# A change to a kernel

A Trainium2 kernel in raw Bass for eight cores. Each change is traced through the code before it is run; then its result is given, and at the end why.

## The kernel

This version passes the check below. Parts that the changes do not touch are left out, as marked.

~~~python
from contextlib import ExitStack
import concourse.bass as bass
from concourse import mybir
F32 = mybir.dt.float32
F32R = mybir.dt.float32r
ALU = mybir.AluOpType
ACT = mybir.ActivationFunctionType
CORES = 8
P = 128
EPS = 1e-5
DMA = 16
TAPS = 4
NS = 16
# ... lines 14 to 32 left out
ACT_AT = {"split_hi 5": 2.5, "split_hi 6": 3, "split_down 0": 8.36, "split_down 1": 9, "split_hi 7": 9.39,
# ... lines 34 to 36 left out
POOL_AT = {"rsqrt 1 0": -0.89, "rsqrt 2 0": 4.11, "first 0": 5.5, "second 0": 7.25, "first 1": 9.11,
           "second 1": 11, "first 2": 14.5, "second 2": 15.74, "split_lo 5": 15.74, "first 3": 15.74,
           "split_lo 6": 15.74, "split_lo 7": 15.74, "split_down 0": 15.741, "residuals": 15.742,
           "rsqrt 1 1": 15.743, "split_down 1": 15.75, "split_down 2": 15.753, "split_down 3": 15.9,
           "split_down 4": 15.91, "rsqrt 2 1": 15.99, "split_down 5": 15.99, "split_down 6": 15.99,
           "split_down 7": 15.99}
def placed(table, start, end):
# ... lines 44 to 50 stand in the diff
    DI = win.shape[1] // 2
    NT = DI // P
    WIDE = NT * L
    FT = FF // P
    PAIRS = NE * FT // 2
# ... lines 56 to 61 stand in the diff
    NR = NS // 4
    TOTAL = NCH * NS
    SPLITS = range(PAIRS - 2, NCH * PAIRS - 2)
    assert DM == P and NT == 2 and NCH == 2 and NJ == 2 and WIDE == 512
    with ExitStack() as ctx:
        def sb(name, shape, dt=F32):
            return ctx.enter_context(nc.sbuf_tensor(name, shape, dt))
        def bank(name):
            return ctx.enter_context(nc.psum_tensor(name, [P, 512], F32))
        def sem(name):
            return ctx.enter_context(nc.semaphore(name))
        par = sb("par", [P, PACKED])
        a_neg = sb("a_neg", [P, NT, NS])
# ... lines 75 to 83 stand in the diff
        b2_rows = sb("b2_rows", [P, DM])
        w_stage = sb("w_stage", [P, STAGE_RING, 2, FF])
        w_hi = sb("w_hi", [P, NE, 2, FF], F32R)
        w_lo = sb("w_lo", [P, NE, 2, FF], F32R)
        w_down = sb("w_down", [P, NE, FF])
        ident = sb("ident", [P, P])
        ident_r = sb("ident_r", [P, P], F32R)
        diag_d = sb("diag_d", [P, NT, P])
        idle = sb("idle", [P, 256], mybir.dt.bfloat16)
        pick = sb("pick", [XP, BC])
        pick_r = sb("pick_r", [XP, BC], F32R)
        minus_half = sb("minus_half", [P, NJ])
        xf = sb("xf", [P, NCH, NJ, DM])
        xb = sb("xb", [P, NCH, NJ, DM])
        xn = sb("xn", [P, NCH, NJ, DM])
        xnT = sb("xnT", [P, NCH, TAPS - 1 + L])
        xc = sb("xc", [P, NCH, WIDE])
        sz = sb("sz", [P, NCH, WIDE])
# ... lines 102 to 108 stand in the diff
            dA = scans_only.enter_context(nc.sbuf_tensor("dA", [P, DA_RING, NT, L], F32))
            w = scans_only.enter_context(nc.sbuf_tensor("w", [P, W_RING, WIDE], F32))
        wd_hi = sb("wd_hi", [P, NE, FF], F32R)
        wd_lo = sb("wd_lo", [P, NE, FF], F32R)
        hm_hi = sb("hm_hi", [P, 2, 2 * L], F32R)
        hm_lo = sb("hm_lo", [P, 2, 2 * L], F32R)
# ... lines 115 to 121 stand in the diff
        hT = sb("hT", [P, L])
        fh = wconv
        x_hi = sb("x_hi", [P, NCH, L], F32R)
        x_lo = sb("x_lo", [P, NCH, L], F32R)
        sg = sb("sg", [P, 2, 2 * L])
# ... lines 127 to 129 left out
        stats = sb("stats", [P, 4, NCH, NJ, 6])
        mv = sb("mv", [P, 4, NCH, NJ, 2])
        ve = sb("ve", [P, 4, NCH, NJ])
        rstd = sb("rstd", [P, 4, NCH, NJ])
        ps_g = [bank("ps_g0"), bank("ps_g1")]
        ps_u = [bank("ps_u0"), bank("ps_u1")]
        ps_m = bank("ps_m")
        ps_b = bank("ps_b")
        ps_c = bank("ps_c")
# ... lines 139 to 146 stand in the diff
        bc_stored, stored = sem("bc_stored"), sem("stored")
        b_loaded = [sem(f"b_loaded{r}") for r in range(B_RING)]
# ... lines 149 to 155 stand in the diff
        ln_var = [sem(f"ln_var{k}") for k in range(4)]
        ln_rstd = [sem(f"ln_rstd{k}") for k in range(4)]
        ln_done = [sem(f"ln_done{k}") for k in range(4)]
        turned = [sem(f"turned{k}") for k in range(4)]
        xnT_ready, conv_done, z_done, xc_ready, sz_ready = (
            sem("xnT_ready"), sem("conv_done"), sem("z_done"), sem("xc_ready"), sem("sz_ready"))
        xproj_done, bc_hi, bc_ready, dt_done = sem("xproj_done"), sem("bc_hi"), sem("bc_ready"), sem("dt_done")
        dt_ready, u_ready = sem("dt_ready"), sem("u_ready")
        b_spread, b_copied, bc_rows, c_spread = sem("b_spread"), sem("b_copied"), sem("bc_rows"), sem("c_spread")
        w_first, dA_ready, w_ready, scanned, read_out, y_summed, dx_added, first_added, second_added, quad_added = (
            sem("w_first"), sem("dA_ready"), sem("w_ready"), sem("scanned"), sem("read_out"), sem("y_summed"), sem("dx_added"),
            sem("first_added"), [sem("second_added_pool"), sem("second_added_dve")], sem("quad_added"))
        y2_ready, out_done, x1_ready, xs_ready, hT_ready, xs1_ready = (
            sem("y2_ready"), sem("out_done"), sem("x1_ready"), sem("xs_ready"), sem("hT_ready"), sem("xs1_ready"))
        ffn1_done, fh_ready, ffn2_done, x2_ready = sem("ffn1_done"), sem("fh_ready"), sem("ffn2_done"), sem("x2_ready")
        x_hi_ready, x_lo_ready = sem("x_hi_ready"), sem("x_lo_ready")
        gates_full, ups_full, silu_ready, hm_ready, hm_hi_ready, hm_lo_ready, down_done = (
            sem("gates_full"), sem("ups_full"), sem("silu_ready"), sem("hm_ready"), sem("hm_hi_ready"),
            sem("hm_lo_ready"), sem("down_done"))
        yT_ready, res_ready = sem("yT_ready"), sem("res_ready")
        def col(name, k=0):
            return par[:, PACK[name][0] + k:PACK[name][0] + k + 1]
        def tile(t):
            return slice(t * L, (t + 1) * L)
        def blk(j):
            return slice(j * P, (j + 1) * P)
        def split_turn(e):
            return (e - SPLITS.start // 2) % NE
        def slot(c, n):
            return hc[:, (n + c * (n // 4)) % HC_RING, :]
        def since(eng, s, value):
            if value > 0:
                eng.wait_ge(s, value)
        def twice(a):
            return a.unsqueeze(1).to_broadcast([P, NT, L])
        def both(a):
            return a.rearrange("p (t l) -> p t l", t=NT)
        block = ctx.enter_context(nc.Block())
        @block.sync
        def _(sp):
            def load_expert(e):
                since(sp, w_hi_made, e - STAGE_RING + 1)
                since(sp, w_lo_made, e - STAGE_RING + 1)
                slot = w_stage[:, e % STAGE_RING, :, :]
                done = stage_loaded[e % STAGE_RING]
                sp.dma_start(slot[:, 0, :], wg[e, :, :]).then_inc(done, DMA)
                sp.dma_start(slot[:, 1, :], wu[e, :, :]).then_inc(done, DMA)
            def load_down(e):
                sp.dma_start(w_down[:, e, :].rearrange("p (k d) -> p k d", d=DM),
                             wd[e, :, :].rearrange("(k p) d -> p k d", p=P)).then_inc(wd_loaded[e], DMA)
            def store_bc(c):
                sp.wait_ge(bc_rows, c + 1)
                sp.dma_start(bc_dram[c, :, :], bc_raw[:, :]).then_inc(bc_stored, DMA)
                sp.wait_ge(bc_stored, DMA * (c + 1))
            def load_b(c, q):
                g = c * NQ + q
                since(sp, w_ready, 2 * (g - B_RING) + 1)
                sp.dma_start(b_rep[:, g % B_RING, :].rearrange("p (i l) -> p i l", i=2),
                             bc_dram[c, 2 * q:2 * q + 2, :].unsqueeze(0).to_broadcast([P, 2, L])
                             ).then_inc(b_loaded[g % B_RING], DMA)
            def load_c(q):
                since(sp, read_out, NS + 2 * (q - C_RING + 1) if q >= C_RING else 0)
                sp.dma_start(c_rep[:, q % C_RING, :].rearrange("p (i l) -> p i l", i=2),
                             bc_dram[1, NS + 2 * q:NS + 2 * q + 2, :].unsqueeze(0).to_broadcast([P, 2, L])
                             ).then_inc(c_loaded[q % C_RING], DMA)
# ... lines 221 to 244 stand in the diff
            for q in range(NQ):
                load_b(1, q)
                load_c(q)
                if q == NQ - 3:
                    load_expert(6)
                    load_expert(7)
            for c in range(NCH):
                store(c)
            sp.wait_ge(stored, DMA * NCH)
        @block.tensor
        def _(pe):
            mm = nc.tensor.matmul
            def turn(k, c, dst, src):
                for j in range(NJ):
                    last = nc.tensor.transpose(dst[:, blk(j)], src[:, blk(j)], ident[:, :])
                last.then_inc(turned[k], 1)
            def wake(times, dst):
                pe.wait_ge(zeroed, 1)
                for _ in range(times):
                    mm(dst[:, 0:256], idle[:, 0:P], idle[:, :], start=True, stop=True)
            def turn1(c):
                pe.wait_ge(ln_done[0], c + 1)
                pe.wait_ge(ident_made, 1)
                turn(0, c, ps_g[c], xn[:, c, :, :].rearrange("p j d -> p (j d)"))
            def conv(c, t):
                if t == 0:
                    pe.wait_ge(xnT_ready, c + 1)
                since(pe, xc_ready, NT * (c - 1) + t + 1)
                for k in range(TAPS):
                    pe.wait_ge(wconv_made, k + 1)
                    last = mm(ps_u[t][:, 0:L], wconv[:, k, blk(t)], xnT[:, c, k:k + L],
                              start=(k == 0), stop=(k == TAPS - 1))
# ... lines 277 to 283 stand in the diff
                last.then_inc(z_done, 1)
# ... lines 285 to 302 stand in the diff
                              start=True, stop=True)
                last.then_inc(s, 1)
            def spread_b():
                pe.wait_ge(bc_ready, 1)
                spread(ps_b, 0, 0, b_spread)
# ... lines 308 to 314 stand in the diff
                if q == 0:
                    pe.wait_ge(dt_ready, NT)
                    pe.wait_ge(diag_made, NT)
                    for t in range(NT):
                        mm(ps_y[:, tile(t)], diag_d[:, t, :], xc[:, 0, tile(t)], start=(t == 0), stop=False)
                for n in (2 * q, 2 * q + 1):
                    pe.wait_ge(read_out, n + 1)
                    mm(ps_y[:, :], ident[:, :], slot(0, n), start=False, stop=n == NS - 1).then_inc(y_summed, 1)
            def sum_quad(r):
# ... lines 324 to 326 left out
                mm(ps_y[:, :], ident[:, :], slot(1, 4 * r), start=(r == 0), stop=(r == NR - 1)).then_inc(y_summed, 1)
            def add_in(a, dst):
                for j in range(NJ):
                    mm(dst[:, blk(j)], ident[:, :], a[:, j, :], start=(j == 0), stop=False)
            def out_proj(c, dst):
# ... lines 332 to 334 left out
                pe.wait_ge(tailw_loaded, 3 * DMA)
                for j in range(NJ):
                    for t in range(NT):
                        last = mm(dst[:, blk(j)], y2[:, t * L + j * P:t * L + (j + 1) * P], wout_sb[:, t, :],
                                  start=(c == 1 and j == 0 and t == 0), stop=(j == NJ - 1 and t == NT - 1))
                last.then_inc(out_done, 1)
            def turn23(k, c, dst):
                pe.wait_ge(ln_done[k], c + 1)
                turn(k, c, dst, xn[:, c, :, :].rearrange("p j d -> p (j d)"))
            def ffn1(c, f, dst):
                if f == 0:
                    pe.wait_ge(hT_ready, c + 1)
                mm(dst[:, 0:L], w1_sb[:, blk(f)], hT[:, :], start=True, stop=True).then_inc(ffn1_done, 1)
            def ffn2(c, f, dst):
                pe.wait_ge(fh_ready, FFT * c + f + 1)
                for j in range(NJ):
                    last = mm(dst[:, blk(j)], fh[:, f, blk(j)], w2_sb[:, f, :], start=(c == 1 and f == 0 and j == 0),
                              stop=(f == FFT - 1 and j == NJ - 1))
                if f == FFT - 1:
                    last.then_inc(ffn2_done, 1)
            def up(c, p):
                g, (e, half) = c * PAIRS + p, divmod(p, 2)
                pe.wait_ge(w_lo_made, e + 1)
                pe.wait_ge(w_hi_made, e + 1)
                if p == 0:
                    pe.wait_ge(x_hi_ready, c + 1)
                since(pe, hm_ready, g - 1)
                for part, dst, s in ((0, ps_g[p % 2], gates_full), (1, ps_u[p % 2], ups_full)):
                    for i in range(2):
                        f = blk(2 * half + i)
                        mm(dst[:, tile(i)], w_lo[:, e, part, f], x_hi[:, c, :], start=True, stop=False)
                        mm(dst[:, tile(i)], w_hi[:, e, part, f], x_hi[:, c, :], start=False, stop=False)
                        if p == 0 and part == 0 and i == 0:
                            pe.wait_ge(x_lo_ready, c + 1)
                        last = mm(dst[:, tile(i)], w_hi[:, e, part, f], x_lo[:, c, :], start=False, stop=True)
                    last.then_inc(s, 1)
            def down(c, p):
                g, (e, half) = c * PAIRS + p, divmod(p, 2)
                acc = ps_m[:, 0:L]
                if p == 0:
                    if c == 0:
                        pe.wait_ge(bc_ready, NCH)
# ... lines 377 to 387 left out
                for i in range(2):
                    f, t, stop = blk(2 * half + i), tile(i), g in (PAIRS - 1, SPLITS.stop - 1) and i == 1
                    if split:
                        mm(acc, wd_hi[:, e, f], hm_hi[:, p % 2, t], start=False, stop=False)
                        mm(acc, wd_hi[:, e, f], hm_lo[:, p % 2, t], start=False, stop=False)
                        last = mm(acc, wd_lo[:, e, f], hm_hi[:, p % 2, t], start=False, stop=stop)
                    else:
                        last = mm(acc, w_down[:, e, f], hm[:, p % 2, t], start=False, stop=stop)
                last.then_inc(down_done, 1)
            def down_turned(p, dst):
# ... lines 398 to 400 left out
                e, half = divmod(p, 2)
                pe.wait_ge(wd_loaded[e], DMA)
                for i in range(2):
                    for j in range(NJ):
                        last = mm(dst[:, blk(j)], hm[:, p % 2, i * L + j * P:i * L + (j + 1) * P],
                                  w_down[:, e, blk(2 * half + i)], start=(p == PAIRS - 2 and i == 0 and j == 0),
                                  stop=(p == PAIRS - 1 and i == 1 and j == NJ - 1))
                last.then_inc(down_done, 1)
            def add_turned(dst):
                pe.wait_ge(yT_ready, NCH)
                for j in range(NJ):
                    mm(dst[:, blk(j)], yT[:, blk(j)], ident[:, :], start=False, stop=False)
            def turn4(c, dst):
                pe.wait_ge(yT_ready, c + 1)
                turn(3, c, dst, yT)
# ... lines 416 to 428 stand in the diff
            z(0)
            z(1)
            spread_c(1)
            for q in range(NQ):
                sum_y(q)
                if q + 2 < NQ:
                    spread_c(q + 2)
# ... lines 436 to 442 stand in the diff
            pe.wait_ge(dt_ready, NT * NCH)
            turn23(1, 0, ps_u[0])
            pe.wait_ge(xs_ready, 1)
            add_in(xs[:, 0, :].rearrange("p (j d) -> p j d", d=DM), ps_g[0])
            wake(3, ps_m)
            for f, dst in enumerate((ps_g[1], ps_u[1], ps_m)):
                ffn1(0, f, dst)
# ... lines 450 to 453 left out
            wake(20, ps_m)
            turn23(2, 0, ps_g[1])
            wake(7, ps_m)
# ... lines 457 to 480 left out
            down_turned(PAIRS - 1, ps_b)
        @block.scalar
        def _(act):
            fn = nc.scalar.activation
            def evac1(c):
                act.wait_ge(turned[0], c + 1)
                act.wait_ge(par_loaded, DMA)
                fn(xnT[:, c, TAPS - 1:], ps_g[c][:, 0:L], ACT.Identity, scale=col("g1"), bias=col("b1")).then_inc(xnT_ready, 1)
            def silu_x(c, t):
                act.wait_ge(conv_done, NT * c + t + 1)
                fn(xc[:, c, tile(t)], ps_u[t][:, 0:L], ACT.Silu, bias=col("conv_b", t)).then_inc(xc_ready, 1)
            def silu_z(c):
                act.wait_ge(z_done, c + 1)
# ... lines 494 to 501 stand in the diff
                g = c * NS + n
# ... lines 503 to 521 stand in the diff
            def relu(c, f, src):
                act.wait_ge(ffn1_done, FFT * c + f + 1)
                since(act, ffn2_done, c)
                fn(fh[:, f, :], src[:, 0:L], ACT.Relu, bias=col("ffn_b1", f)).then_inc(fh_ready, 1)
            def split_x(c, src):
                act.wait_ge(turned[2], c + 1)
                fn(x_hi[:, c, :], src[:, 0:L], ACT.Copy).then_inc(x_hi_ready, 1)
            def split_hi(e):
                act.wait_ge(stage_loaded[e % STAGE_RING], 2 * DMA * (e // STAGE_RING + 1))
                fn(w_hi[:, e, :, :], w_stage[:, e % STAGE_RING, :, :], ACT.Copy).then_inc(w_hi_made, 1)
            def split_down(k):
                e = (SPLITS.start // 2 + k) % NE
                act.wait_ge(scanned, TOTAL)
                act.wait_ge(wd_loaded[e], DMA)
                fn(wd_hi[:, e, :], w_down[:, e, :], ACT.Copy).then_inc(wd_hi_made, 1)
            def silu(c, p):
                g = c * PAIRS + p
                act.wait_ge(gates_full, g + 1)
                since(act, hm_ready, g - 1)
                fn(sg[:, p % 2, :], ps_g[p % 2][:, :], ACT.Silu).then_inc(silu_ready, 1)
            def hm_high(g):
                act.wait_ge(hm_ready, g + 1)
                if g - 2 in SPLITS:
                    act.wait_ge(down_done, g - 1)
                    act.wait_ge(hm_lo_ready, g - 1 - SPLITS.start)
                fn(hm_hi[:, g % 2, :], hm[:, g % 2, :], ACT.Copy).then_inc(hm_hi_ready, 1)
            def take_sum(c):
# ... lines 549 to 570 stand in the diff
                        silu_x(1, t)
# ... lines 572 to 579 stand in the diff
            for n in range(NS):
                exps(1, n)
            nc.scalar.preload_act_table_set("silu_and_others")
            for g in range(NCH * PAIRS):
# ... lines 584 to 587 left out
                for name, numbers in placed(ACT_AT, g, g + 1):
                    if name == "split_hi":
                        split_hi(*numbers)
# ... lines 591 to 602 left out
        def _(dve):
            tt, ts, stt = nc.vector.tensor_tensor, nc.vector.tensor_scalar, nc.vector.scalar_tensor_tensor
            def ln_stats(k, c, src):
                for j in range(NJ):
                    last = nc.vector.bn_stats(stats[:, k, c, j, :], src[:, blk(j)])
                last.then_inc(ln_steps[k], 1)
                dve.wait_ge(ln_steps[k], 2 * c + 1)
                for j in range(NJ):
                    last = nc.vector.bn_aggr(mv[:, k, c, j, :], stats[:, k, c, j, :])
                last.then_inc(ln_steps[k], 1)
                dve.wait_ge(ln_steps[k], 2 * c + 2)
                ts(ve[:, k, c, :], mv[:, k, c, :, 1], EPS, None, ALU.add).then_inc(ln_var[k], 1)
            def ln_norm(k, c, dst, src):
                dve.wait_ge(ln_rstd[k], c + 1)
                for j in range(NJ):
                    last = ts(dst[:, j, :], src[:, blk(j)], mv[:, k, c, j, 0:1], rstd[:, k, c, j:j + 1],
                              ALU.subtract, ALU.mult)
                return last
# ... lines 621 to 625 left out
            def evac1(c):
                dve.wait_ge(turned[0], c + 1)
                dve.wait_ge(par_loaded, DMA)
                ts(xnT[:, c, TAPS - 1:], ps_g[c][:, 0:L], col("g1"), col("b1"), ALU.mult, ALU.add).then_inc(xnT_ready, 1)
            def norm1_end(c):
# ... lines 631 to 656 stand in the diff
                dve.wait_ge(dA_ready, g + 1)
                dve.wait_ge(*((w_ready, g) if g else (w_first, 1)))
                since(dve, read_out, g - H_RING + 1)
                nc.vector.tensor_tensor_scan(h[:, g % H_RING, :], dA[:, g % DA_RING, :, :].rearrange("p t l -> p (t l)"),
                                             w[:, g % W_RING, :], 0.0, ALU.mult, ALU.add).then_inc(scanned, 1)
            def read(c, n):
# ... lines 663 to 682 left out
                tt(both(slot(c, n)), both(h[:, g % H_RING, :]), twice(c_pair[:, tile(n % 2)]), ALU.mult).then_inc(read_out, 1)
# ... lines 684 to 689 left out
            def add_quad(r):
                dve.wait_ge(first_added, r + 1)
                if r == NR - 1:
                    dve.wait_ge(read_out, TOTAL)
                    tt(slot(1, 4 * r + 2), slot(1, 4 * r + 2), slot(1, 4 * r + 3), ALU.add).then_inc(second_added[1], 1)
# ... lines 695 to 697 left out
                tt(slot(1, 4 * r), slot(1, 4 * r), slot(1, 4 * r + 2), ALU.add).then_inc(quad_added, 1)
            def gate(c):
# ... lines 700 to 702 left out
                if c:
                    for t in range(NT):
                        stt(y2[:, tile(t)], xc[:, c, tile(t)], col("D", t), ps_y[:, tile(t)], ALU.mult, ALU.add).then_inc(dx_added, 1)
                    dve.wait_ge(dx_added, NT)
                tt(y2[:, :], y2[:, :] if c else ps_y[:, :], sz[:, c, :], ALU.mult).then_inc(y2_ready, 1)
            def norm2(c, src):
                dve.wait_ge(out_done, c + 1)
                if c:
                    tt(x1[:, :], flat(c), src[:, 0:L], ALU.add).then_inc(x1_ready, 1)
# ... lines 712 to 717 left out
            def residuals(src):
                dve.wait_ge(xb_ready, 1)
                tt(xs[:, 0, :], xb[:, 0, :, :].rearrange("p j d -> p (j d)"), src[:, 0:L], ALU.add).then_inc(xs_ready, 1)
            def norm3(c, src):
                dve.wait_ge(ffn2_done, c + 1)
                if c:
                    dve.wait_ge(xs1_ready, 1)
                    tt(x1[:, :], xs[:, c, :], src[:, 0:L], ALU.add).then_inc(x2_ready, 1)
# ... lines 726 to 731 left out
            def evac2(c, src):
                dve.wait_ge(turned[1], c + 1)
                ts(hT[:, :], src[:, 0:L], col("g2"), col("b2"), ALU.mult, ALU.add).then_inc(hT_ready, 1)
            def relu(c, f, src):
                dve.wait_ge(ffn1_done, FFT * c + f + 1)
                ts(fh[:, f, :], src[:, 0:L], col("ffn_b1", f), 0.0, ALU.add, ALU.max).then_inc(fh_ready, 1)
            def split_hi(e):
                dve.wait_ge(stage_loaded[e % STAGE_RING], 2 * DMA * (e // STAGE_RING + 1))
                nc.vector.tensor_copy(w_hi[:, e, :, :], w_stage[:, e % STAGE_RING, :, :]).then_inc(w_hi_made, 1)
            def high_x(c, src):
                dve.wait_ge(turned[2], c + 1)
                nc.vector.tensor_copy(x_hi[:, c, :], src[:, 0:L]).then_inc(x_hi_ready, 1)
            def split_x(c, src):
                dve.wait_ge(x_hi_ready, c + 1)
                tt(x_lo[:, c, :], src[:, 0:L], x_hi[:, c, :].bitcast(F32), ALU.subtract).then_inc(x_lo_ready, 1)
            def times(c, p):
# ... lines 748 to 752 left out
                else:
                    since(dve, down_done, g - 1)
                tt(hm[:, p % 2, :], sg[:, p % 2, :], ps_u[p % 2][:, :], ALU.mult).then_inc(hm_ready, 1)
            def hm_low(g):
# ... lines 757 to 759 left out
                tt(hm_lo[:, g % 2, :], hm[:, g % 2, :], hm_hi[:, g % 2, :].bitcast(F32), ALU.subtract).then_inc(hm_lo_ready, 1)
            def norm4(c, src):
                if c == 0:
                    dve.wait_ge(turned[3], 1)
                else:
                    dve.wait_ge(down_done, NCH * PAIRS)
                ln_stats(3, c, src[:, 0:L])
# ... lines 767 to 796 stand in the diff
                for name, numbers in placed(DVE_AT, start, end):
                    if name == "scan":
                        scan(1, *numbers)
# ... lines 800 to 805 left out
                    if name == "norm2":
                        norm2(1, ps_b)
# ... lines 808 to 838 left out
            for g in range(NCH * PAIRS):
# ... lines 840 to 844 left out
            norm4(1, ps_b)
            norm4_end(1, ps_b)
        @block.gpsimd
        def _(pool):
            tt = nc.gpsimd.tensor_tensor
# ... lines 850 to 855 stand in the diff
                q = c * NQ + n // 2
                if q == 0:
                    pool.wait_ge(b_copied, 1)
                else:
                    pool.wait_ge(b_loaded[q % B_RING], DMA * (q // B_RING + (q % B_RING > 0)))
                since(pool, scanned, g - W_RING + 1)
                tt(both(w[:, g % W_RING, :]), both(u[:, c, :]), twice(b_rep[:, q % B_RING, tile(n % 2)]),
                   ALU.mult).then_inc(w_ready, 1)
            def add(r, first, s):
                n = 4 * r + first
                pool.wait_ge(read_out, NS + n + 2)
                tt(slot(1, n), slot(1, n), slot(1, n + 1), ALU.add).then_inc(s, 1)
            def add_bias():
                pool.wait_ge(b2_loaded, DMA)
                for c in range(NCH):
                    pool.wait_ge(x_loaded[c], DMA)
                    tt(xb[:, c, :, :], xf[:, c, :, :], b2_rows[:, :].unsqueeze(1).to_broadcast([P, NJ, DM]),
                       ALU.add).then_inc(xb_ready, 1)
            def residuals():
                pool.wait_ge(xb_ready, NCH)
                pool.wait_ge(x1_ready, 1)
                tt(xs[:, 1, :], x1[:, :], xb[:, 1, :, :].rearrange("p j d -> p (j d)"), ALU.add).then_inc(xs1_ready, 1)
            def split_lo(e):
                pool.wait_ge(w_hi_made, e + 1)
                tt(w_lo[:, e, :, :], w_stage[:, e % STAGE_RING, :, :], w_hi[:, e, :, :].bitcast(F32),
                   ALU.subtract).then_inc(w_lo_made, 1)
            def split_down(k):
                e = (SPLITS.start // 2 + k) % NE
                pool.wait_ge(wd_hi_made, k + 1)
                tt(wd_lo[:, e, :], w_down[:, e, :], wd_hi[:, e, :].bitcast(F32), ALU.subtract).then_inc(wd_lo_made, 1)
            nc.gpsimd.memset(minus_half[:, :], -0.5).then_inc(consts_made, 1)
            nc.gpsimd.memset(ident[:, :], 0.0).then_inc(pick_steps, 1)
# ... lines 888 to 890 left out
            nc.gpsimd.affine_select(out=ident[:, :], in_=ident[:, :], compare_op=ALU.not_equal, fill=1.0,
                                    base=0, pattern=[[-1, P]], channel_multiplier=1).then_inc(ident_made, 1)
            rsqrt(0, 0)
            for part in range(2):
                nc.gpsimd.affine_select(out=pick[:, :], in_=pick[:, :], compare_op=ALU.not_equal, fill=1.0,
                                        base=-part * LO, pattern=[[-1, BC]], channel_multiplier=1).then_inc(pick_steps, 1)
                pool.wait_ge(pick_steps, 3 + part)
            pool.wait_ge(ident_made, 1)
# ... lines 899 to 909 stand in the diff
                if n >= 0:
                    dbx(1, n)
                for name, numbers in placed(POOL_AT, n, n + 1):
# ... lines 913 to 918 left out
                    if name == "split_lo":
                        split_lo(*numbers)
# ... lines 921 to 926 left out
def kernel(L0_attn_x, L0_attn_in_proj_w, L0_attn_conv_w, L0_attn_conv_b, L0_attn_x_proj_w, L0_attn_dt_proj_w,
# ... lines 928 to 930 left out
    import numpy as np
    import concourse.bacc as bacc
    from concourse.bass_utils import run_bass_kernel_spmd
    def channels(a, tail=1):
        a = np.asarray(a).reshape(-1, P, tail)
        return a.transpose(1, 0, 2).reshape(P, -1)
    parts = {
        "g1": channels(L0_attn_ln1_g), "b1": channels(L0_attn_ln1_b),
        "g2": channels(L0_attn_ln2_g), "b2": channels(L0_attn_ln2_b),
        "conv_b": channels(L0_attn_conv_b), "dt_b": channels(L0_attn_dt_proj_b), "D": channels(L0_attn_D),
        "ffn_b1": channels(L0_attn_ffn_b1), "A_log": channels(L0_attn_A_log, NS),
    }
# ... lines 943 to 958 stand in the diff
        "ffn_b2": np.broadcast_to(np.asarray(L0_attn_ffn_b2), (P, P)),
        "wg": np.asarray(L0_ffn_Wg), "wu": np.asarray(L0_ffn_Wu), "wd": np.asarray(L0_ffn_Wd),
    }
    shared = {k: np.ascontiguousarray(v) for k, v in shared.items()}
    x = np.asarray(L0_attn_x)
    per = x.shape[0] // CORES
    in_maps = [{"x": np.ascontiguousarray(x[i * per:(i + 1) * per]), **shared} for i in range(CORES)]
    nc = bacc.Bacc("TRN2", target_bir_lowering=False, num_devices=1, dynamic_dma_scratch_size=1024)
    args = {k: nc.dram_tensor(k, v.shape, mybir.dt.from_np(v.dtype), kind="ExternalInput").ap()
            for k, v in in_maps[0].items()}
    out = nc.dram_tensor("out", in_maps[0]["x"].shape, F32, kind="ExternalOutput").ap()
    bc_dram = nc.dram_tensor("bc_dram", (per, 2 * NS, x.shape[1]), F32).ap()
    build(nc, **args, bc_dram=bc_dram, out=out)
    r = run_bass_kernel_spmd(nc, in_maps, core_ids=list(range(CORES)))
    return np.concatenate([r.results[i]["out"] for i in range(CORES)], axis=0)
~~~

## The check

Each version is built for the chip and then run in the instruction-level simulator with its race detector on. The run must end, and the outputs must be finite and agree with the reference within bounds. A version can fail by a data race, a semaphore race, a deadlock, NaN or inf, wrong values, a read of memory that it has not written, or a refusal by the build. The simulator fills memory that was never written with NaN and refuses most reads of bytes that still belong to an earlier tile. The race detector takes semaphore waits and drains, with what follows from them, as order. Queue order serves between TensorE's matmuls and transposes, except in the row-tile case below; on another engine it does not order a compute instruction's write after an earlier compute instruction's read, whatever the distance. It also counts as data races, when nothing orders them, two engines on one PSUM bank and 32-partition quadrant, reads included; two matmuls from different row tiles of one tiling mode into one bank and quadrant; and two Pool instructions in which different Q7 cores both read or both write the same 16 partitions, the cores being counted from each operand's start partition. A wait on an engine's compute instruction covers its earlier compute instructions. Most reads of SBUF or PSUM bytes last written under another tensor's name are refused, padding included.

## Change 1, to the kernel above

~~~diff
--- before.py
+++ after.py
@@ -44,7 +44,7 @@
     for key in sorted((k for k, at in table.items() if start <= at < end), key=table.get):
         name, *numbers = key.split()
         yield name, [int(n) for n in numbers]
-def build(nc, x, packed, conv_rows, win, xproj, dtproj, wout, w1, w2, ffn_b2, wg, wu, wd, bc_dram, out):
+def build(nc, x, packed, conv_rows, win, xproj, rank_w, wout, w1, w2, ffn_b2, wg, wu, wd, bc_dram, out):
     NCH, L, DM = x.shape
     NE, _, FF = wg.shape
     NJ = L // P
@@ -56,6 +56,7 @@
     FFT = w1.shape[1] // P
     BC = 2 * NS
     XP = xproj.shape[1]
+    RANK = rank_w.shape[0]
     LO = 64
     DA_RING, W_RING, H_RING, HC_RING, STAGE_RING, B_RING, C_RING = 14, 6, 3, 4, 3, 4, 4
     NQ = NS // 2
@@ -75,9 +76,11 @@
         win_sb = sb("win_sb", [P, 2 * DI])
         wconv = sb("wconv", [P, TAPS, DI])
         xproj_sb = sb("xproj_sb", [P, NT, XP])
-        dtw = sb("dtw", [XP, DI])
-        dtw_hi = sb("dtw_hi", [XP, DI], F32R)
-        dtw_lo = sb("dtw_lo", [XP, DI], F32R)
+        conv_row = sb("conv_row", [1, TAPS * DI])
+        ones = sb("ones", [1, P])
+        rank_sb = sb("rank_sb", [RANK, 2 * DI])
+        wdt = sb("wdt", [P, NT, DI])
+        bc_raw = sb("bc_raw", [BC, L])
         wout_sb = sb("wout_sb", [P, NT, DM])
         w1_sb = sb("w1_sb", [P, FFT * P])
         w2_sb = sb("w2_sb", [P, FFT, DM])
@@ -102,7 +105,6 @@
         bc = sb("bc", [XP, NCH, L], F32R)
         dt = sb("dt", [P, NCH, WIDE])
         u = sb("u", [P, NCH, WIDE])
-        bc_raw = dtw[0:BC, :]
         b_rep = sb("b_rep", [P, B_RING, 2 * L])
         c_rep = sb("c_rep", [P, C_RING, 2 * L])
         with ExitStack() as scans_only:
@@ -115,7 +117,6 @@
         assert 2 * NE * FF + 4 * 2 * L == (DA_RING + W_RING) * WIDE
         h = sb("h", [P, H_RING, WIDE])
         hc = sb("hc", [P, HC_RING, WIDE])
-        conv_sb = hc[:, 0:2, :].rearrange("p a b -> p (a b)")
         y2 = win_sb
         x1 = sb("x1", [P, L])
         xs = dt[:, :, 0:L]
@@ -139,8 +140,8 @@
         ps_y = bank("ps_y")
         ps_cs = [ps_c, ps_b]
         ps_dt = [ps_y, ps_u[0]]
-        par_loaded, conv_loaded, win_loaded = sem("par_loaded"), sem("conv_loaded"), sem("win_loaded")
-        xproj_loaded, dtw_loaded, tailw_loaded, b2_loaded, xb_ready = sem("xproj_loaded"), sem("dtw_loaded"), sem("tailw_loaded"), sem("b2_loaded"), sem("xb_ready")
+        par_loaded, conv_loaded, win_loaded, winz_loaded = sem("par_loaded"), sem("conv_loaded"), sem("win_loaded"), sem("winz_loaded")
+        xproj_loaded, rank_loaded, tailw_loaded, b2_loaded, xb_ready = sem("xproj_loaded"), sem("rank_loaded"), sem("tailw_loaded"), sem("b2_loaded"), sem("xb_ready")
         x_loaded = [sem(f"x_loaded{c}") for c in range(NCH)]
         stage_loaded = [sem(f"stage_loaded{r}") for r in range(STAGE_RING)]
         wd_loaded = [sem(f"wd_loaded{e}") for e in range(NE)]
@@ -149,7 +150,7 @@
         c_loaded = [sem(f"c_loaded{r}") for r in range(C_RING)]
         zeroed, ident_made, consts_made, pick_steps = sem("zeroed"), sem("ident_made"), sem("consts_made"), sem("pick_steps")
         a_exp, a_made, diag_made = sem("a_exp"), sem("a_made"), sem("diag_made")
-        wconv_made, dtw_split = sem("wconv_made"), sem("dtw_split")
+        taps_spread, wconv_made, wdt_done, wdt_ready = sem("taps_spread"), sem("wconv_made"), sem("wdt_done"), sem("wdt_ready")
         w_hi_made, w_lo_made = sem("w_hi_made"), sem("w_lo_made")
         wd_hi_made, wd_lo_made = sem("wd_hi_made"), sem("wd_lo_made")
         ln_steps = [sem(f"ln_steps{k}") for k in range(4)]
@@ -221,24 +222,25 @@
             def store(c):
                 sp.wait_ge(res_ready, c + 1)
                 sp.dma_start(out[c, :, :].rearrange("(j p) d -> p j d", p=P), res[:, c, :, :]).then_inc(stored, DMA)
-            for c in range(NCH):
+            def load_x(c):
                 sp.dma_start(xf[:, c, :, :], x[c, :, :].rearrange("(j p) d -> p j d", p=P)).then_inc(x_loaded[c], DMA)
-                if c == 0:
-                    sp.dma_start(win_sb[:, :], win).then_inc(win_loaded, DMA)
+            load_x(0)
+            sp.dma_start(win_sb[:, 0:DI], win[:, 0:DI]).then_inc(win_loaded, DMA)
+            load_x(1)
             sp.dma_start(xproj_sb[:, :, :], xproj.rearrange("(t p) n -> p t n", p=P)).then_inc(xproj_loaded, DMA)
-            sp.dma_start(dtw[:, :], dtproj).then_inc(dtw_loaded, DMA)
+            sp.dma_start(win_sb[:, DI:2 * DI], win[:, DI:2 * DI]).then_inc(winz_loaded, DMA)
             for e in range(STAGE_RING):
                 load_expert(e)
             store_bc(0)
             for q in range(1, B_RING):
                 load_b(0, q)
-            for e in range(STAGE_RING, 6):
-                load_expert(e)
             sp.dma_start(wout_sb[:, :, :], wout.rearrange("(t p) n -> p t n", p=P)).then_inc(tailw_loaded, DMA)
             sp.dma_start(w1_sb[:, :], w1).then_inc(tailw_loaded, DMA)
             sp.dma_start(w2_sb[:, :, :], w2.rearrange("(k p) n -> p k n", p=P)).then_inc(tailw_loaded, DMA)
             for q in range(B_RING, NQ):
                 load_b(0, q)
+            for e in range(STAGE_RING, 6):
+                load_expert(e)
             for e in range(NE):
                 load_down(e)
             store_bc(1)
@@ -277,7 +279,7 @@
                 last.then_inc(conv_done, 1)
             def z(c):
                 pe.wait_ge(xnT_ready, c + 1)
-                pe.wait_ge(win_loaded, DMA)
+                pe.wait_ge(winz_loaded, DMA)
                 for t in range(NT):
                     last = mm(ps_g[c][:, tile(t)], win_sb[:, DI + t * P:DI + (t + 1) * P],
                               xnT[:, c, TAPS - 1:], start=True, stop=True)
@@ -285,18 +287,30 @@
             def x_proj(c):
                 pe.wait_ge(xc_ready, NT * (c + 1))
                 pe.wait_ge(xproj_loaded, DMA)
-                since(pe, bc_ready, c)
+                pe.wait_ge(wdt_ready, 1)
+                since(pe, bc_rows, c)
                 for t in range(NT):
                     last = mm(ps_m[0:XP, 0:L], xproj_sb[:, t, :], xc[:, c, tile(t)], start=(t == 0), stop=(t == NT - 1))
                 last.then_inc(xproj_done, 1)
-            def dt_proj(c):
-                pe.wait_ge(bc_ready, c + 1)
-                pe.wait_ge(dtw_split, 2)
-                since(pe, xc_ready, NT * NCH * c)
+            def spread_taps():
+                pe.wait_ge(zeroed, 2)
+                pe.wait_ge(conv_loaded, DMA)
+                for i, dst in enumerate((ps_b, ps_c)):
+                    mm(dst[:, :], ones[:, :], conv_row[:, i * WIDE:(i + 1) * WIDE], start=True, stop=True).then_inc(taps_spread, 1)
+            def fold_dt():
+                pe.wait_ge(rank_loaded, DMA)
                 for t in range(NT):
-                    mm(ps_dt[c][:, tile(t)], dtw_hi[:, blk(t)], bc[:, c, :], start=True, stop=False)
-                    last = mm(ps_dt[c][:, tile(t)], dtw_lo[:, blk(t)], bc[:, c, :], start=False, stop=True)
-                last.then_inc(dt_done, 1)
+                    last = mm(ps_m[:, tile(t)], rank_sb[:, blk(t)], rank_sb[:, DI:2 * DI], start=True, stop=True)
+                last.then_inc(wdt_done, 1)
+            def dt_proj(c, k):
+                pe.wait_ge(xc_ready, NT * c + k + 1)
+                if k == 0:
+                    pe.wait_ge(wdt_ready, 1)
+                for t in range(NT):
+                    last = mm(ps_dt[c][:, tile(t)], wdt[:, k, blk(t)], xc[:, c, tile(k)], start=(k == 0 and t == 0),
+                              stop=(k == NT - 1))
+                    if k == NT - 1:
+                        last.then_inc(dt_done, 1)
             def spread(dst, c, n0, s):
                 for i in range(2):
                     last = mm(dst[:, tile(i)], pick_r[:, n0 + i:n0 + i + 1].to_broadcast([XP, P]), bc[:, c, :],
@@ -308,7 +322,7 @@
             def spread_c(q):
                 pe.wait_ge(bc_ready, 1)
                 if q == 1:
-                    pe.wait_ge(w_first, 1)
+                    pe.wait_ge(b_copied, 1)
                 since(pe, read_out, 2 * (q - 1))
                 spread(ps_cs[q % 2], 0, NS + 2 * q, c_spread)
             def sum_y(q):
@@ -416,13 +430,17 @@
             def front(c):
                 for t in range(NT):
                     conv(c, t)
-            wake(22, ps_b)
+            wake(12, ps_y)
+            spread_taps()
+            fold_dt()
+            wake(4, ps_y)
             turn1(0)
-            wake(6, ps_b)
+            wake(3, ps_y)
             front(0)
+            dt_proj(0, 0)
             turn1(1)
+            dt_proj(0, 1)
             x_proj(0)
-            dt_proj(0)
             spread_b()
             spread_c(0)
             front(1)
@@ -436,7 +454,8 @@
                 if q == 2:
                     x_proj(1)
                 if q == 3:
-                    dt_proj(1)
+                    for k in range(NT):
+                        dt_proj(1, k)
             out_proj(0, ps_g[0])
             pe.wait_ge(bc_rows, NCH)
             wake(24, ps_m)
@@ -494,8 +513,8 @@
                 fn(sz[:, c, :], ps_g[c][:, :], ACT.Silu).then_inc(sz_ready, 1)
             def softplus(c):
                 nc.scalar.preload_act_table_set("softplus")
-                act.wait_ge(dt_done, c + 1)
                 for t in range(NT):
+                    act.wait_ge(dt_done, NT * c + t + 1)
                     fn(dt[:, c, tile(t)], ps_dt[c][:, tile(t)], ACT.Softplus, bias=col("dt_b", t)).then_inc(dt_ready, 1)
                 nc.scalar.preload_act_table_set("exp_and_others")
             def exps(c, n):
@@ -503,19 +522,21 @@
                 act.wait_ge(dt_ready, NT * (c + 1))
                 if n == 0 and c == 0:
                     act.wait_ge(a_made, 1)
-                    act.wait_ge(zeroed, 3)
+                    act.wait_ge(zeroed, 4)
                 since(act, scanned, g - DA_RING + 1)
                 for t in range(NT):
                     last = fn(dA[:, g % DA_RING, t, 1:L], dt[:, c, t * L + 1:(t + 1) * L], ACT.Exp,
                               scale=a_neg[:, t, n:n + 1])
                 last.then_inc(dA_ready, 1)
             def copy_b():
-                act.wait_ge(b_spread, 1)
+                act.wait_ge(w_first, 1)
                 fn(b_rep[:, 0, L:2 * L], ps_b[:, L:2 * L], ACT.Copy).then_inc(b_copied, 1)
-            def take_bc(c):
-                act.wait_ge(bc_ready, c + 1)
-                since(act, bc_stored, DMA * c)
-                fn(bc_raw[:, :], ps_m[0:BC, 0:L], ACT.Copy).then_inc(bc_rows, 1)
+            def take_wdt():
+                act.wait_ge(wdt_done, 1)
+                fn(wdt[:, :, :].rearrange("p t n -> p (t n)"), ps_m[:, :], ACT.Copy).then_inc(wdt_ready, 1)
+            def diag(t):
+                act.wait_ge(ident_made, 1)
+                fn(diag_d[:, t, :], ident[:, :], ACT.Copy, scale=col("D", t)).then_inc(diag_made, 1)
             def evac2(c, src):
                 act.wait_ge(turned[1], c + 1)
                 fn(hT[:, :], src[:, 0:L], ACT.Identity, scale=col("g2"), bias=col("b2")).then_inc(hT_ready, 1)
@@ -549,22 +570,28 @@
                 act.wait_ge(down_done, (PAIRS, SPLITS.stop)[c])
                 since(act, turned[3], c)
                 fn(yT[:, :], ps_m[:, 0:L], ACT.Copy).then_inc(yT_ready, 1)
+            act.dma_start(conv_row[:, :], conv_rows).then_inc(conv_loaded, DMA)
             act.dma_start(par[:, :], packed).then_inc(par_loaded, DMA)
-            act.dma_start(conv_sb, conv_rows).then_inc(conv_loaded, DMA)
+            act.dma_start(rank_sb[:, :], rank_w).then_inc(rank_loaded, DMA)
             act.dma_start(b2_rows[:, :], ffn_b2).then_inc(b2_loaded, DMA)
             nc.scalar.preload_act_table_set("exp_and_others")
             act.wait_ge(par_loaded, DMA)
             lo, hi = PACK["A_log"]
             fn(a_neg[:, :, :].rearrange("p t n -> p (t n)"), par[:, lo:hi], ACT.Exp).then_inc(a_exp, 1)
             nc.scalar.preload_act_table_set("silu_and_others")
+            take_wdt()
             evac1(0)
             for t in range(NT):
+                diag(t)
+            for t in range(NT):
                 silu_x(0, t)
-            take_bc(0)
             softplus(0)
-            copy_b()
             for n in range(NS):
                 exps(0, n)
+                if n == 0:
+                    copy_b()
+                if n == 5:
+                    split_hi(2)
                 if n == 9:
                     nc.scalar.preload_act_table_set("silu_and_others")
                     for t in range(NT):
@@ -572,8 +599,6 @@
                     silu_z(0)
                     silu_z(1)
                     nc.scalar.preload_act_table_set("exp_and_others")
-                if n == 12:
-                    take_bc(1)
             softplus(1)
             for e in range(3, 5):
                 split_hi(e)
@@ -631,26 +656,22 @@
                 ln_norm(0, c, xn[:, c, :, :], flat(c)).then_inc(ln_done[0], 1)
             def scale_taps():
                 dve.wait_ge(win_loaded, DMA)
-                dve.wait_ge(conv_loaded, DMA)
                 for k in range(TAPS):
-                    tt(wconv[:, k, :], win_sb[:, 0:DI], conv_sb[:, k * DI:(k + 1) * DI], ALU.mult).then_inc(wconv_made, 1)
-            def split_dtw():
-                dve.wait_ge(dtw_loaded, DMA)
-                nc.vector.tensor_copy(dtw_hi[:, :], dtw[:, :]).then_inc(dtw_split, 1)
-                dve.wait_ge(dtw_split, 1)
-                tt(dtw_lo[:, :], dtw[:, :], dtw_hi[:, :].bitcast(F32), ALU.subtract).then_inc(dtw_split, 1)
+                    dve.wait_ge(taps_spread, k // 2 + 1)
+                    tt(wconv[:, k, :], win_sb[:, 0:DI], (ps_b, ps_c)[k // 2][:, tile(k % 2)], ALU.mult).then_inc(wconv_made, 1)
             def split_bc(c):
                 dve.wait_ge(xproj_done, c + 1)
                 nc.vector.tensor_copy(bc[:, c, :], ps_m[0:XP, 0:L]).then_inc(bc_hi, 1)
                 dve.wait_ge(bc_hi, c + 1)
                 tt(bc[LO:XP, c, :], ps_m[LO:XP, 0:L], bc[LO:XP, c, :].bitcast(F32), ALU.subtract).then_inc(bc_ready, 1)
+                since(dve, bc_stored, DMA * c)
+                nc.vector.tensor_copy(bc_raw[:, :], ps_m[0:BC, 0:L]).then_inc(bc_rows, 1)
             def dt_x(c):
                 dve.wait_ge(dt_ready, NT * (c + 1))
                 tt(u[:, c, :], dt[:, c, :], xc[:, c, :], ALU.mult).then_inc(u_ready, 1)
             def dbx():
                 dve.wait_ge(u_ready, 1)
                 dve.wait_ge(b_spread, 1)
-                dve.wait_ge(b_copied, 1)
                 tt(both(w[:, 0, :]), both(u[:, 0, :]), twice(ps_b[:, 0:L]), ALU.mult).then_inc(w_first, 1)
             def scan(c, n):
                 g = c * NS + n
@@ -767,30 +788,25 @@
             def norm4_end(c, src):
                 ln_norm(3, c, res[:, c, :, :], src[:, 0:L]).then_inc(res_ready, 1)
             nc.vector.memset(idle[:, :], 0.0).then_inc(zeroed, 1)
+            nc.vector.memset(ones[:, :], 1.0).then_inc(zeroed, 1)
             nc.vector.memset(dA[:, :, :, 0:1], 0.0).then_inc(zeroed, 1)
             nc.vector.memset(xnT[:, :, 0:TAPS - 1], 0.0).then_inc(zeroed, 1)
             norm1(0)
             norm1_end(0)
             scale_taps()
             norm1(1)
+            dve.wait_ge(a_exp, 1)
+            ts(a_neg[:, :, :], a_neg[:, :, :], -1.0, None, ALU.mult).then_inc(a_made, 1)
             norm1_end(1)
-            split_dtw()
             split_hi(0)
             evac1(1)
-            split_hi(1)
-            dve.wait_ge(par_loaded, DMA)
-            dve.wait_ge(ident_made, 1)
-            for t in range(NT):
-                ts(diag_d[:, t, :], ident[:, :], col("D", t), None, ALU.mult).then_inc(diag_made, 1)
             split_bc(0)
-            split_hi(2)
-            dve.wait_ge(a_exp, 1)
-            ts(a_neg[:, :, :], a_neg[:, :, :], -1.0, None, ALU.mult).then_inc(a_made, 1)
-            dt_x(0)
             dbx()
             for q in range(NQ):
                 scans(0, q)
                 reads(0, q)
+                if q == 0:
+                    split_hi(1)
                 if q == 3:
                     split_bc(1)
             def beside(start, end):
@@ -850,6 +866,9 @@
             def rsqrt(k, c):
                 pool.wait_ge(ln_var[k], c + 1)
                 tt(rstd[:, k, c, :], ve[:, k, c, :], minus_half[:, :], ALU.pow).then_inc(ln_rstd[k], 1)
+            def dt_x(c):
+                pool.wait_ge(dt_ready, NT * (c + 1))
+                tt(u[:, c, :], dt[:, c, :], xc[:, c, :], ALU.mult).then_inc(u_ready, 1)
             def dbx(c, n):
                 g = c * NS + n
                 pool.wait_ge(u_ready, c + 1)
@@ -899,11 +918,14 @@
             nc.gpsimd.tensor_copy(pick_r[:, :], pick[:, :]).then_inc(consts_made, 1)
             nc.gpsimd.tensor_copy(ident_r[:, :], ident[:, :]).then_inc(consts_made, 1)
             rsqrt(0, 1)
-            add_bias()
-            for e in range(3):
-                split_lo(e)
+            split_lo(0)
+            dt_x(0)
             for n in range(1, NS):
                 dbx(0, n)
+                if n == 4:
+                    add_bias()
+                if n in (6, 10):
+                    split_lo((n - 2) // 4)
             for e in range(3, 5):
                 split_lo(e)
             for n in range(-1, NS):
@@ -943,16 +965,14 @@
     xp = np.asarray(L0_attn_x_proj_w)
     dtw = np.asarray(L0_attn_dt_proj_w).T
     rank = dtw.shape[0]
-    half = np.concatenate([xp[rank:], xp[:rank]], axis=0)
+    half = xp[rank:]
     gap = np.zeros_like(xp, shape=(64 - len(half), xp.shape[1]))
-    no_bc = np.zeros_like(dtw, shape=(len(half) - rank, dtw.shape[1]))
-    no_gap = np.zeros_like(dtw, shape=(64 - len(half), dtw.shape[1]))
     shared = {
         "packed": np.concatenate([parts[k] for k in PACK], axis=1),
-        "conv_rows": np.broadcast_to(np.asarray(L0_attn_conv_w).reshape(-1, TAPS).T.reshape(1, -1), (P, TAPS * 2 * P)),
+        "conv_rows": np.asarray(L0_attn_conv_w).reshape(-1, TAPS).T.reshape(1, -1),
         "win": np.asarray(L0_attn_in_proj_w).T,
         "xproj": np.concatenate([half, gap, half], axis=0).T,
-        "dtproj": np.concatenate([no_bc, dtw, no_gap, no_bc, dtw], axis=0),
+        "rank_w": np.concatenate([xp[:rank], dtw], axis=1),
         "wout": np.asarray(L0_attn_out_proj_w).T,
         "w1": np.asarray(L0_attn_ffn_w1).T,
         "w2": np.asarray(L0_attn_ffn_w2).T,
~~~

### Trace

1. Hunks in order.
- Signature: `rank_w` replaces `dtproj`; `RANK` is added.
- SBUF: `dtw`, `dtw_hi`, `dtw_lo` go; `conv_row`, `ones`, `rank_sb`, `wdt`, `bc_raw` come; the `conv_sb` alias of `hc` goes.
- Semaphores: `winz_loaded`, `rank_loaded`, `taps_spread`, `wdt_done`, `wdt_ready` are new; `dtw_split` and `dtw_loaded` go.
- Sync queue: `win` arrives in halves; experts 3 to 5 load after the `load_b(0, q)` loop.
- Tensor: `spread_taps` (ps_b, ps_c), `fold_dt` (ps_m), `dt_proj(c, k)` (ps_y, ps_u[0]); `dt_done` is now incremented per tile.
- Scalar: `softplus` waits per tile, `take_wdt` and `diag` are new, `copy_b` waits `w_first`, `split_hi(2)` sits at n == 5, and `take_bc` goes.
- Vector: taps are read from PSUM, `split_bc` writes `bc_raw`, `split_hi(1)` moves to q == 0, `dt_x(0)` leaves.
- Pool: `dt_x(0)` and spread-out `split_lo` calls. Host: new packing.

2. Space and operands. Removed per partition: 3 x 1024 B. Added: 4096 + 512 + 2048 + 2048 + 1024 = 9728 B, so growth is 6656 B. The total cannot be formed, since constants such as PACKED are left out. `ones` [1, 128] against `conv_row` [1, 512] is a K = 1 matmul filling one 512-column fp32 bank, which is legal. `rank_sb[:, blk(t)]` is [RANK, 128] against [RANK, 256], giving 256 columns at `tile(t)`. These operands fit.

3. New bytes before first read. `ones`: the memset is the second `zeroed` increment, and `pe.wait_ge(zeroed, 2)` covers it. `conv_row` has `conv_loaded`, `rank_sb` has `rank_loaded`. `exps` now waits 4, matching idle, ones, dA, xnT. The z half of `win` has `winz_loaded`; `scale_taps` reads only the first half. `wdt` is written by `take_wdt` and read after `wdt_ready`. All are covered.

4. Does ps_m get two users at once? `fold_dt` writes it, `take_wdt` waits `wdt_done`, and `x_proj` waits `wdt_ready`. For c = 1, `since(pe, bc_rows, c)` waits until the third Vector read of `split_bc(0)`. The removed `take_bc` waits are replaced by `bc_rows` behind that copy and `since(dve, bc_stored, DMA * c)`. Ordered.

5. Do the tap reads collide with writes in ps_b or ps_c? `taps_spread` 1 frees ps_b while the second matmul writes ps_c, a different bank. `spread_b` writes ps_b only after `bc_ready` 1, which follows `scale_taps` on Vector. Then Vector's `dbx` reads ps_b, `copy_b` waits `w_first`, and `spread_c(1)` waits `b_copied`. The two readers and the next writer form a chain, so this suspicion closes.

6. Accumulation in `dt_proj`. For k = 0, t = 0 the start clears the bank bits; k = 0, t = 1 finds clear bits and overwrites; k = 1 adds in both halves. `turn1(1)` in between writes ps_g[1]. Algebraically `wdt[:, k, blk(t)]` is input block k against output block t. Values are sound. For c = 1, bank ps_u[0] was read by `silu_x(1, 0)`, the third `xc_ready`; the wait is NT*1 + 0 + 1 = 3. Closed.

7. Can Scalar read a dt bank while TensorE still writes it? At k = 1 the loop issues t = 0 with `last.then_inc(dt_done, 1)`, then t = 1 with its own increment. `softplus(0)` does `act.wait_ge(dt_done, NT * c + t + 1)`: t = 0 needs 1, which the first matmul alone supplies. It then reads `ps_dt[0][:, tile(0)]`, which is ps_y columns 0 to 255. The second matmul is writing ps_y columns 256 to 511. `bank` makes [P, 512] fp32 = 2048 B, one bank, and both accesses span all four quadrants. The Trainium skill's PSUM page says that a TensorE write against a ScalarE read in the same bank and quadrant collides even at disjoint columns. The old code incremented `dt_done` only after all matmuls.

8. Does another wait close it? Between that wait and the activation there is nothing else on Scalar, and t = 1 on TensorE has no wait on Scalar. The second `dt_done` wait comes only before the tile 1 activation. The pair is unordered on every schedule. With c = 1, the wait is 3 and the bank is ps_u[0]: the read of tile 0 is again unordered against the t = 1 write. The fault occurs for both sequences.

9. Remaining places: `w_hi_made`. Vector does `split_hi(0)`, then `split_hi(1)` after the q = 0 reads; Scalar does `split_hi(2)` after `exps(0, 5)`. `exps` waits `since(act, scanned, g - DA_RING + 1)`, which for g up to 5 is negative, and `copy_b` waits only for `w_first`, before the scans. So the increments of experts 1 and 2 are unordered, and Pool's `split_lo(1)` at n == 6, waiting for 2, can be met by either. This is a semaphore race as well, possibly letting `w_hi` of expert 1 be read early. It is met later than `softplus(0)`.

10. Deadlock at start? `split_lo(0)` needs `split_hi(0)`, whose own wait is for the staged load. `dt_x(0)` needs `dt_ready` 2, then Vector's `dbx` gets `u_ready`, then `copy_b` gets `w_first`. `exps(0, 0)` already stands before `copy_b`, so the first scan's dA is available. Experts 4 and 5 wait for `w_lo_made` 2 and 3, supplied at n = 6 and 10, whose B rows are loaded ahead of the experts. No cycle is visible.

11. Weighing. Two faults remain: the ps_y bank shared by the tile 0 softplus and the tile 1 matmul, and the later `w_hi_made` ambiguity. The bank conflict comes first in program time and no order excludes it, so a data race is forecast, with the semaphore race as the second candidate.

Verdict before the run: it fails with a data race (chance of passing: 4 in 100).

### Result

The version was refused by the build.

~~~text
AssertionError: ran out of SBUF while allocating tensor sg (dt.float32[128, 2, 512]); need 4096B, have 4064B (base=225280, top=229344)
  line 991, in kernel: build(nc, **args, bc_dram=bc_dram, out=out)
  line 127, in build: sg = sb("sg", [P, 2, 2 * L])
  line 69, in sb: return ctx.enter_context(nc.sbuf_tensor(name, shape, dt))
~~~

## Trying a fix

The message says that `sg` needs 4096 B per partition while 4064 B lie between base 225280 and top 229344. Change 1 removed three 1024 B `dtw` tensors and added `conv_row` 4096, `ones` 512, `rank_sb` 2048, `wdt` 2048 and `bc_raw` 1024: growth 6656. Replacing the `conv_sb` view of `hc` by an own tensor is the largest part. `stats` to `rstd` still need 640 B after `sg`, beside left-out lines, so 32 B is not enough; returning all 6656 is sure to be. The three operands read only at the start total exactly that and fit in `hc`, whose first use comes later. The ring needs no shrinking. Steps 7 to 9 also found the shared dt bank and the ambiguous `w_hi_made`; both are mended.

~~~diff
--- before.py
+++ after.py
@@ -77,7 +77,4 @@
         wconv = sb("wconv", [P, TAPS, DI])
         xproj_sb = sb("xproj_sb", [P, NT, XP])
-        conv_row = sb("conv_row", [1, TAPS * DI])
-        ones = sb("ones", [1, P])
-        rank_sb = sb("rank_sb", [RANK, 2 * DI])
         wdt = sb("wdt", [P, NT, DI])
         bc_raw = sb("bc_raw", [BC, L])
@@ -118,4 +115,7 @@
         h = sb("h", [P, H_RING, WIDE])
         hc = sb("hc", [P, HC_RING, WIDE])
+        conv_row = hc[0:1, 0:2, :].rearrange("p a b -> p (a b)")
+        rank_sb = hc[0:RANK, 2, :]
+        ones = hc[0:1, 3, 0:P]
         y2 = win_sb
         x1 = sb("x1", [P, L])
@@ -514,6 +514,6 @@
             def softplus(c):
                 nc.scalar.preload_act_table_set("softplus")
+                act.wait_ge(dt_done, NT * (c + 1))
                 for t in range(NT):
-                    act.wait_ge(dt_done, NT * c + t + 1)
                     fn(dt[:, c, tile(t)], ps_dt[c][:, tile(t)], ACT.Softplus, bias=col("dt_b", t)).then_inc(dt_ready, 1)
                 nc.scalar.preload_act_table_set("exp_and_others")
@@ -592,4 +592,5 @@
                     copy_b()
                 if n == 5:
+                    act.wait_ge(w_hi_made, 2)
                     split_hi(2)
                 if n == 9:
~~~

The space total returns to that of the passing kernel. Vector's `read` writes `hc` only after `split_bc(0)`, whose `xproj_done` wait covers `spread_taps` and `fold_dt`. Softplus now waits for both matmuls of the bank, and expert 2's increment follows expert 1's. The new Scalar wait needs only the first scans and reads, whose `dA` is already queued. Left-out uses of `hc` and a fault hidden by the refused build remain the risk; passing is more likely than not. Chance of passing: 77 in 100.

The patched version stopped with an error in the simulator.

~~~text
RuntimeError: I-206: start=False matmul into ps_y outside an open accumulation group in that PSUM bank (none started, already stopped, or the data belongs to another group): missing start=True?
~~~

### A second try, on top of the first

The run shows that the first fault is gone: SBUF fits and the simulator executes, so a second fault that the refused build hid now shows. I-206 names a `start=False` matmul into `ps_y` with no open group. In `dt_proj(0, k)` the only start is at k = 0, t = 0. At k = 1 both t = 0 and t = 1 carry `stop=(k == NT - 1)`, so t = 0 closes the bank's group and t = 1, with `start=False`, arrives after the stop. `out_proj` and `down_turned` set one start and one stop, on the last matmul of the bank. The repair has to stop only there too. A second start would clear the bank's bits, so t = 1 would lose its k = 0 part. The same line serves `ps_u[0]` at c = 1.

~~~diff
--- before.py
+++ after.py
@@ -309,5 +309,5 @@
                 for t in range(NT):
                     last = mm(ps_dt[c][:, tile(t)], wdt[:, k, blk(t)], xc[:, c, tile(k)], start=(k == 0 and t == 0),
-                              stop=(k == NT - 1))
+                              stop=(k == NT - 1 and t == NT - 1))
                     if k == NT - 1:
                         last.then_inc(dt_done, 1)
~~~

Each dt bank now has one start, on its first matmul, and one stop, on its fourth. The t = 1 column half finds clear bits at k = 0 and adds at k = 1, so both halves are whole. Softplus already waits for both increments, after the stop. Counts and space stay as they are. A race or a stall further on, at lines that this stop hid, is the remaining risk. Chance of passing: 80 in 100.

The patched version passed the check.

The run confirms that the whole patch passes; it was not run on a chip. It cures the SBUF fault and keeps change 1. No run tested the new dt wait or the new `w_hi_made` wait alone. "needs only the first scans and reads" is false: `split_hi(1)` also waits for `stage_loaded`. "`out_proj` [...] set one start" is false for c = 0, where `add_in` starts the bank. "growth 6656" and "The space total returns to that of the passing kernel" are not exact. The new packing also takes XP from 96 + rank to 96, so `xproj_sb` loses 8 * rank bytes per partition. Before padding, the growth is 6656 - 8 * rank, and the patched total lies 8 * rank bytes below the passing kernel's.

## Why change 1 failed

The rule that decides comes from the allocator: every tensor takes its bytes on all partitions, even `conv_row` with one. Before the change both staging areas were views, `conv_sb` of `hc` and `bc_raw` of `dtw`, and cost nothing.

The second rule is the simulator's: in this kernel an accumulating matmul needs an open group, and one stop closes it for the bank. The old `dt_proj` opened and closed a group per tile. The Trainium skill's PSUM page says that the stop flag has no observable effect on hardware, so there the sums were already right.

On a chip. The build refuses this version, so no program exists and nothing reaches a chip.

The trace in hindsight. Step 2 went wrong. Its growth of 6656 B misses that `xproj_sb` shrinks by 8 * rank bytes with XP, and then it dropped the matter: "The total cannot be formed, since constants such as PACKED are left out."

Most of that total can be formed. The assertion fixes NE * FF = 4096, the two pairs per expert of `divmod(p, 2)` give FT = 4 and so FF = 512, `xproj` gives XP = 96, and `parts` gives PACKED as 42 + FFT; only FFT stays open, at 3 or more from the printed `ffn1` loop and at most 4, since `fh = wconv` has TAPS = 4 rows. With FFT = 4, the printed tensors through `x_lo` add up to 224088 B before padding. `sg` brings 228184, and `stats`, `mv`, `ve` and `rstd` bring 228824. If `dynamic_dma_scratch_size=1024` takes 1024 B of each partition, the sum passes 229376 before any left-out tensor; the message's base, 1192 B above 224088, leaves room for it.

Step 6 followed the starts of `dt_proj` and called the values sound, but did not follow the stops, which the simulator refused in the first try's run.

The `dt_done` bank conflict of steps 7 and 8 and the `w_hi_made` race of step 9 are supported by the printed code, but no run showed either: the build stopped first, and the patched version already carries both waits. The ranking in step 11 failed because a build refusal precedes any race.

To carry over. When a change turns views of existing SBUF tensors into tensors of their own, add the printed tensors in bytes, counting a one-partition tensor at its full row. Bound the unknown dimensions instead of dropping the sum. When a loop over partial sums moves outside the loop over tiles of one bank, follow the stop flags as well as the starts.
